# A change to a kernel

A Trainium2 kernel in Tile. Each change is traced through the code before it is run; then its result is given, and at the end why.

## The inputs

From the reference program:

~~~python
kernel_name = 'mk_hybrid_d2_jaxref_r8_a6b881'
~~~

The reference program's inputs, by name, type and shape:

~~~text
L0_attn_a_x: float32 [2, 1024, 128]
L0_attn_a_Wq: float32 [128, 128]
L0_attn_a_bq: float32 [128]
L0_attn_a_Wk: float32 [128, 128]
L0_attn_a_bk: float32 [128]
L0_attn_a_Wv: float32 [128, 128]
L0_attn_a_bv: float32 [128]
L0_attn_a_Wo: float32 [128, 128]
L0_attn_a_bo: float32 [128]
L0_attn_b_wqk: float32 [128, 128]
L0_attn_b_wov: float32 [128, 128]
L0_ffn_gate_w: float32 [8, 128]
L0_ffn_w1: float32 [8, 128, 128]
L0_ffn_b1: float32 [8, 128]
L0_ffn_w2: float32 [8, 128, 128]
L0_ffn_b2: float32 [8, 128]
L0_ffn_w3: float32 [8, 128, 128]
L0_ffn_b3: float32 [8, 128]
L0_ffn_sw1: float32 [256, 128]
L0_ffn_sw2: float32 [256, 128]
L0_ffn_sw3: float32 [128, 256]
L1_attn_a_Wq: float32 [128, 128]
L1_attn_a_bq: float32 [128]
L1_attn_a_Wk: float32 [128, 128]
L1_attn_a_bk: float32 [128]
L1_attn_a_Wv: float32 [128, 128]
L1_attn_a_bv: float32 [128]
L1_attn_a_Wo: float32 [128, 128]
L1_attn_a_bo: float32 [128]
L1_attn_a_pos_emb: float32 [1, 8, 125]
L1_attn_b_qA: float32 [4, 4, 4]
L1_attn_b_qS: float32 [4, 32, 32]
L1_attn_b_qb: float32 [128]
L1_attn_b_kA: float32 [4, 4, 4]
L1_attn_b_kS: float32 [4, 32, 32]
L1_attn_b_kb: float32 [128]
L1_attn_b_vA: float32 [4, 4, 4]
L1_attn_b_vS: float32 [4, 32, 32]
L1_attn_b_vb: float32 [128]
L1_attn_b_oA: float32 [4, 4, 4]
L1_attn_b_oS: float32 [4, 32, 32]
L1_attn_b_ob: float32 [128]
L1_attn_b_g1: float32 [128]
L1_attn_b_b1: float32 [128]
L1_attn_b_g2: float32 [128]
L1_attn_b_b2: float32 [128]
L1_ffn_Wqkv: float32 [6, 128, 3072]
L1_ffn_q_scale: float32 [6, 64]
L1_ffn_k_scale: float32 [6, 64]
L1_ffn_Wo: float32 [6, 1024, 128]
L1_ffn_ln_g: float32 [6, 128]
L1_ffn_ln_b: float32 [6, 128]
L1_ffn_W1: float32 [6, 128, 682]
L1_ffn_b1: float32 [6, 682]
L1_ffn_W2: float32 [6, 341, 128]
L1_ffn_b2: float32 [6, 128]
~~~

## The kernel

This version passes the check below. Parts that the changes do not touch are left out, as marked.

~~~python
import math
from contextlib import ExitStack
import numpy as np
import concourse.bass as bass
import concourse.tile as tile
from concourse import mybir
from concourse.bass import ds, ts
F32 = mybir.dt.float32
BF16 = mybir.dt.bfloat16
AF = mybir.ActivationFunctionType
ALU = mybir.AluOpType
AX = mybir.AxisListType
PSUM = bass.MemoryType.PSUM
P = 128
B, N, D = 2, 1024, 128
T = B * N
NBLK = T // 512
EPS = 1e-5
NEG = -1e30
HEADS, DH, WIN = 16, 8, 64
E = 8
DEPTH, LH, LD, LW = 6, 16, 64, 32
INNER = LH * LD
DI = int(D * 4 * 2 / 3)
QK_SCALE = 8.0
XW = N + 4
NT = N // P
EARLY = ("attn_a0", "ffn0", "attn_b0", "ffn0", "attn_a1")
# ... lines 29 to 34 stand in the diff
        self.cpool = ctx.enter_context(tc.tile_pool(name="const", bufs=1))
        self.small = ctx.enter_context(tc.tile_pool(name="small", bufs=4))
        self.lnp = ctx.enter_context(tc.tile_pool(name="lnp", bufs=2))
        self.xt = [self.cpool.tile([P, 512], F32, tag=f"xt{i}", name=f"xt{i}") for i in range(NBLK)]
        self.ident = self.load("ident", [P, P])
        self.eps = self.cpool.tile([P, 1], F32, tag="eps", name="eps")
        self.nc.gpsimd.memset(self.eps, EPS)
    def load(self, name, shape, pool=None, src=None, eng=None, tag=None):
        pool = pool or self.cpool
        w = pool.tile(shape, F32, tag=tag or name, name=f"{name}_sb")
        (eng or self.nc.sync).dma_start(w, self.t[name] if src is None else src)
        return w
    def load_rows(self, name, n, pool):
        return self.load(name, [P, n], pool, self.t[name].partition_broadcast(P))
    def load_early(self, pool):
        t = self.t
        def get(name):
            return self.load(name, list(t[name].shape), pool)
        self.w = {n: get(n) for n in ("a0", "a0_mask", "f0", "f0_sel", "b0", "b0_mask", "a1")}
        self.w["a0_bv"] = self.load_rows("a0_bv", D, pool)
        self.w["a1_rows"] = self.load_rows("a1_rows", 3 * D, pool)
    def read_x(self):
        nc = self.nc
        with self.tc.tile_pool(name="rx", bufs=2) as sb, self.tc.tile_pool(
            name="rxp", bufs=2, space=PSUM
        ) as ps:
            for b in range(NBLK):
                xn = sb.tile([P, 4, P], F32, tag="xn", name=f"xin{b}")
                nc.sync.dma_start(xn, self.t["x"][ts(b, 512), :].rearrange("(c p) d -> p c d", p=P))
                tp = ps.tile([P, 4, P], F32, tag="tp", name=f"xinp{b}")
                for c in range(4):
                    nc.tensor.transpose(tp[:, c, :], xn[:, c, :], self.ident)
                nc.scalar.copy(self.xt[b], tp.rearrange("p c d -> p (c d)"))
    def write_x(self):
        nc = self.nc
        with self.tc.tile_pool(name="wx", bufs=2) as sb, self.tc.tile_pool(
            name="wxp", bufs=2, space=PSUM
        ) as ps:
            for b in range(NBLK):
                tp = ps.tile([P, 4, P], F32, tag="tp", name=f"xoutp{b}")
                for c in range(4):
                    nc.tensor.transpose(tp[:, c, :], self.xt[b][:, ts(c, P)], self.ident)
                xn = sb.tile([P, 4, P], F32, tag="xn", name=f"xout{b}")
                nc.vector.tensor_copy(xn, tp)
# ... lines 79 to 87 stand in the diff
        mv = self.small.tile([P, 4, 2], F32, tag="ln_mv", name=f"ln_mv_{key}")
        for c in range(4):
            nc.vector.bn_stats(st[:, c, :], tp[:, c, :])
            nc.vector.bn_aggr(mv[:, c, :], st[:, c, :])
        rs = self.small.tile([P, 4], F32, tag="ln_rs", name=f"ln_rs_{key}")
        if by_exp:
            nc.scalar.activation(rs, mv[:, :, 1], AF.Ln, bias=self.eps)
            nc.scalar.activation(rs, rs, AF.Exp, scale=-0.5)
        else:
            nc.scalar.activation(rs, mv[:, :, 1], AF.Sqrt, bias=self.eps)
            nc.vector.reciprocal(rs, rs)
        xn = self.lnp.tile([P, 4, P], F32, tag="ln_xn", name=f"ln_xn_{key}")
        for c in range(4):
            nc.vector.tensor_scalar(
# ... lines 102 to 110 stand in the diff
        if gain is None:
            nc.scalar.copy(dst, flat)
        else:
            nc.scalar.activation(dst, flat, AF.Identity, bias=bias, scale=gain)
    def to_psum(self, ps, tag, src, name, n=4):
        tp = ps.tile([P, 4, P], F32, tag=tag, name=name)
        for c in range(n):
            self.nc.tensor.transpose(tp[:, c, :], src(c), self.ident)
        return tp
    def attn_a0(self, key):
        nc, tc = self.nc, self.tc
        scale = 1.0 / math.sqrt(DH)
        with ExitStack() as ctx:
            wp = ctx.enter_context(tc.tile_pool(name="a0w", bufs=1))
            sb = ctx.enter_context(tc.tile_pool(name="a0s", bufs=2))
            ps = ctx.enter_context(tc.tile_pool(name="a0ps", bufs=2, space=PSUM))
            wp2 = ctx.enter_context(tc.tile_pool(name="a0av", bufs=1, space=PSUM))
            w, bv, mask = self.w["a0"], self.w["a0_bv"], self.w["a0_mask"]
            wqk = w[:, 0:1024].rearrange("p (s g e) -> p s g e", s=2, g=4)
            wv = w[:, 1024:1152]
            wo = w[:, 1152:1664].rearrange("p (g e) -> p g e", g=4)
            bqk = w[:, 1664:1672].rearrange("p (s g) -> p s g", s=2)
            bo = w[:, 1672:1673]
            def blk(b, k):
                return slice(WIN + 512 * k, WIN + 512 * (k + 1))
            xn, qT, kT, v = [], [], [], []
            for b in range(B):
                xn.append(wp.tile([P, WIN + N], F32, tag=f"xn{b}", name=f"a0xn{b}"))
                qT.append(wp.tile([P, 4, N], F32, tag=f"q{b}", name=f"a0q{b}"))
                kT.append(wp.tile([P, 4, WIN + N], F32, tag=f"k{b}", name=f"a0k{b}"))
                v.append(wp.tile([P, N // WIN, D], F32, tag=f"v{b}", name=f"a0v{b}"))
                nc.gpsimd.memset(xn[b][:, 0:WIN], 0.0)
                nc.gpsimd.memset(kT[b][:, :, 0:WIN], 0.0)
            for b in range(B):
                for k in range(2):
                    self.norm(self.xt[2 * b + k], xn[b][:, blk(b, k)], ps, f"{key}_{b}_{k}")
                    for g in range(4):
                        pq = ps.tile([P, 512], F32, tag="sc", name=f"a0pq{b}{k}{g}", bufs=4)
                        nc.tensor.matmul(pq, wqk[:, 0, g, :], xn[b][:, blk(b, k)], start=True, stop=True)
                        nc.scalar.activation(
                            qT[b][:, g, ts(k, 512)], pq, AF.Identity, bias=bqk[:, 0, g : g + 1]
                        )
                        pk = ps.tile([P, 512], F32, tag="sc", name=f"a0pk{b}{k}{g}", bufs=4)
                        nc.tensor.matmul(pk, wqk[:, 1, g, :], xn[b][:, blk(b, k)], start=True, stop=True)
                        nc.vector.tensor_scalar(
                            kT[b][:, g, blk(b, k)], pk, bqk[:, 1, g : g + 1], None, ALU.add
                        )
                    for c4 in range(2 * k, 2 * k + 2):
                        pv = ps.tile([P, 4, D], F32, tag="sc", name=f"a0pv{b}{c4}", bufs=4)
                        for c in range(4):
                            nc.tensor.matmul(
                                pv[:, c, :], xn[b][:, ds(WIN * (4 * c4 + c), 2 * WIN)], wv,
                                start=True, stop=True,
                            )
                        nc.vector.tensor_tensor(
                            v[b][:, ts(c4, 4), :], pv, bv[:, None, :].to_broadcast([P, 4, D]), ALU.add
# ... lines 167 to 170 left out
            for b in range(B):
                for k in range(2):
                    oT = sb.tile([P, 4, 512], F32, tag="oT", name=f"a0oT{b}{k}")
                    for a in range(4 * k, 4 * k + 4):
                        self.chunk_attention(b, a, qT[b], kT[b], v[b], oT[:, :, ts(a - 4 * k, P)], avs[a % 2], mask, scale, sb, ps)
                    y = ps.tile([P, 512], F32, tag="tp", name=f"a0y{b}{k}")
                    for g in range(4):
                        nc.tensor.matmul(y, wo[:, g, :], oT[:, g, :], start=(g == 0), stop=(g == 3))
                    x = self.xt[2 * b + k]
                    nc.vector.scalar_tensor_tensor(x, y, bo, x, ALU.add, ALU.add)
    def chunk_attention(self, b, a, qT, kT, v, oT, av, mask, scale, sb, ps):
        nc = self.nc
        pr = sb.tile([P, 16, P], F32, tag="pr", name=f"a0pr{b}{a}")
        mx = self.small.tile([P, 16], F32, tag="mx16", name=f"a0mx{b}{a}")
        scs = [ps.tile([P, 4, P], F32, tag="sc", name=f"a0sc{b}{a}{j}", bufs=4) for j in range(4)]
        for g in range(4):
            for c in range(2):
                t0 = P * a + WIN * c
                for j in range(4):
                    rows = slice(32 * j, 32 * j + DH)
                    nc.tensor.matmul(
                        scs[j][ts(c, WIN), g, :], qT[rows, g, ds(t0, WIN)], kT[rows, g, ds(t0, 2 * WIN)],
                        start=True, stop=True,
                    )
        for j in range(4):
            s, m = pr[:, ts(j, 4), :], mx[:, ts(j, 4)]
            src = scs[j]
            if a == 0:
                nc.vector.tensor_tensor(s, src, mask[:, None, :].to_broadcast([P, 4, P]), ALU.add)
                src = s
            nc.vector.tensor_reduce(m, src, AX.X, ALU.max)
            nc.vector.tensor_tensor(s, src, m[:, :, None].to_broadcast([P, 4, P]), ALU.subtract)
        nc.scalar.activation(pr, pr, AF.Exp, scale=scale)
        sm = self.small.tile([P, 16], F32, tag="sm16", name=f"a0sm{b}{a}")
        nc.vector.tensor_reduce(sm, pr, AX.X, ALU.add)
        nc.vector.reciprocal(sm, sm)
        nc.gpsimd.tensor_tensor(pr, pr, sm[:, :, None].to_broadcast([P, 16, P]), ALU.mult)
        pT = []
        for j in range(4):
            tp = self.to_psum(ps, "tp", lambda g: pr[:, 4 * j + g, :], f"a0tp{b}{a}{j}")
            t = sb.tile([P, 4, P], F32, tag="pT", name=f"a0pT{b}{a}{j}", bufs=6)
            nc.scalar.copy(t, tp)
            pT.append(t)
        for g in range(4):
            for c in range(2):
                for j in range(4):
                    nc.tensor.matmul(
                        av[ds(32 * j, DH), g, ts(c, WIN)], v[:, 2 * a + c, ts(4 * g + j, DH)],
                        pT[j][:, g, ts(c, WIN)], start=True, stop=True,
# ... lines 220 to 329 stand in the diff
            cp = ctx.enter_context(tc.tile_pool(name="b0c", bufs=1))
            sb = ctx.enter_context(tc.tile_pool(name="b0s", bufs=2))
            ps = ctx.enter_context(tc.tile_pool(name="b0ps", bufs=2, space=PSUM))
            wqk, wov = self.w["b0"][:, 0:D], self.w["b0"][:, D : 2 * D]
            causal = self.w["b0_mask"]
            xn = [cp.tile([P, N], F32, tag=f"xn{b}", name=f"b0xn{b}") for b in range(B)]
            qT = [cp.tile([P, N], F32, tag=f"q{b}", name=f"b0q{b}") for b in range(B)]
            xw = [cp.tile([P, N // P, D], F32, tag=f"xw{b}", name=f"b0xw{b}") for b in range(B)]
            for b in range(B):
                for k in range(2):
                    x = xn[b][:, ts(k, 512)]
                    self.norm(self.xt[2 * b + k], x, ps, f"{key}_{b}_{k}")
                    pq = ps.tile([P, 512], F32, tag="tp", name=f"b0pq{b}{k}")
                    nc.tensor.matmul(pq, wqk, x, start=True, stop=True)
                    nc.scalar.copy(qT[b][:, ts(k, 512)], pq)
                    pw = ps.tile([P, 4, D], F32, tag="tp", name=f"b0pw{b}{k}")
                    for c in range(4):
                        nc.tensor.matmul(pw[:, c, :], x[:, ts(c, P)], wov, start=True, stop=True)
                    nc.vector.tensor_copy(xw[b][:, ts(k, 4), :], pw)
            for b in range(B):
                for i in range(N // P):
                    n = P * (i + 1)
                    sc = ps.tile([P, N], F32, tag="sc", name=f"b0sc{b}{i}")
                    for c in range(0, n, 512):
                        m = min(512, n - c)
                        nc.tensor.matmul(
                            sc[:, ds(c, m)], qT[b][:, ts(i, P)], xn[b][:, ds(c, m)], start=True, stop=True
                        )
                    nc.vector.tensor_tensor(sc[:, ts(i, P)], sc[:, ts(i, P)], causal, ALU.add)
                    mx = self.small.tile([P, 1], F32, tag="bmx", name=f"b0mx{b}{i}")
                    nc.vector.tensor_reduce(mx, sc[:, 0:n], AX.X, ALU.max, negate=True)
                    pr = sb.tile([P, N], F32, tag="pr", name=f"b0pr{b}{i}")
                    sm = self.small.tile([P, 1], F32, tag="bsm", name=f"b0sm{b}{i}")
                    nc.scalar.activation(pr[:, 0:n], sc[:, 0:n], AF.Exp, bias=mx, accum_out=sm)
                    nc.vector.reciprocal(sm, sm)
                    y = ps.tile([P, D], F32, tag="y", name=f"b0y{b}{i}", bufs=1)
                    for c in range(0, i + 1, 4):
                        m = min(4, i + 1 - c)
                        tp = self.to_psum(ps, "tp", lambda j: pr[:, ts(c + j, P)], f"b0tp{b}{i}{c}", m)
                        pT = sb.tile([P, 4, P], F32, tag="pT", name=f"b0pT{b}{i}{c}", bufs=3)
                        nc.vector.tensor_copy(pT[:, 0:m, :], tp[:, 0:m, :])
# ... lines 371 to 374 left out
                    o = sb.tile([P, D], F32, tag="o", name=f"b0o{b}{i}")
                    nc.vector.tensor_scalar(o, y, sm, None, ALU.mult)
                    tp = ps.tile([P, 4, P], F32, tag="tp", name=f"b0to{b}{i}")
                    nc.tensor.transpose(tp[:, 0, :], o, self.ident)
                    x = self.xt[2 * b + i // 4][:, ts(i % 4, P)]
                    nc.vector.tensor_tensor(x, tp[:, 0, :], x, ALU.add)
    def pair_dots(self, sb, qkv, key):
        nc = self.nc
        dots = sb.tile([P, 2, 2, P], F32, tag="dots", name=f"dots_{key}", bufs=1)
        for s in range(2):
            for t in range(2):
                pd = sb.tile([P, 8, P], F32, tag="pd", name=f"pd_{key}_{s}{t}")
                nc.gpsimd.tensor_tensor(
                    pd, qkv[:, ts(s, 8), 0:D], qkv[:, ts(t, 8), D : 2 * D], ALU.mult
                )
                nc.vector.tensor_reduce(
                    dots[:, s, t, :], pd.rearrange("p c (h d) -> p (c h) d", d=DH), AX.X, ALU.add
                )
        return dots
    def pair_mix(self, sb, qkv, weight, key):
        nc = self.nc
        out = sb.tile([P, 16, D], F32, tag="mix", name=f"mix_{key}", bufs=1)
        def split(x):
            return x.rearrange("p c (h d) -> p c h d", d=DH)
        for s in range(2):
            part = sb.tile([P, 8, D], F32, tag="pd", name=f"part_{key}_{s}")
            dst = out[:, ts(s, 8), :]
            for t, (eng, to) in enumerate(((nc.vector, dst), (nc.gpsimd, part))):
                wt = weight(s, t).rearrange("p (c h) -> p c h", h=HEADS)
                eng.tensor_tensor(
                    split(to), split(qkv[:, ts(t, 8), 2 * D : 3 * D]),
                    wt[:, :, :, None].to_broadcast([P, 8, HEADS, DH]), ALU.mult,
                )
            nc.vector.tensor_tensor(dst, dst, part, ALU.add)
        return out
    def attn_a1(self, key):
        nc, tc = self.nc, self.tc
        scale = 1.0 / DH**0.5
        with ExitStack() as ctx:
            cp = ctx.enter_context(tc.tile_pool(name="a1c", bufs=1))
            sb = ctx.enter_context(tc.tile_pool(name="a1s", bufs=2))
            ps = ctx.enter_context(tc.tile_pool(name="a1ps", bufs=2, space=PSUM))
            w, rows = self.w["a1"], self.w["a1_rows"]
            wqkv, wo, bq, bo = w[:, 0:384], w[:, 384:512], w[:, 512:513], w[:, 513:514]
            emb, heads = w[:, 514:517], w[:, 517:533]
            pe = cp.tile([P, 3, HEADS], F32, tag="pe", name="a1pe")
            nc.gpsimd.tensor_tensor(
                pe, emb[:, :, None].to_broadcast([P, 3, HEADS]),
                heads[:, None, :].to_broadcast([P, 3, HEADS]), ALU.mult,
            )
            qkv = cp.tile([P, 16, 3 * D], F32, tag="qkv", name="a1qkv")
            li = cp.tile([P, 3, 16, HEADS], F32, tag="li", name="a1li")
            for k in range(NBLK):
                x = sb.tile([P, 512], F32, tag="xn", name=f"a1xn{k}")
                self.norm(self.xt[k], x, ps, f"{key}_{k}")
                pq = ps.tile([P, 512], F32, tag="pj", name=f"a1pq{k}", bufs=3)
                nc.tensor.matmul(pq, wqkv[:, 0:D], x, start=True, stop=True)
                qT = sb.tile([P, 512], F32, tag="qT", name=f"a1qT{k}")
                nc.scalar.activation(qT, pq, AF.Identity, bias=bq)
# ... lines 434 to 436 left out
                nc.scalar.copy(li[:, :, ts(k, 4), :], pl.rearrange("p c n h -> p n c h"))
                for c in range(4):
                    pj = ps.tile([P, 3 * D], F32, tag="pj", name=f"a1pj{k}{c}", bufs=3)
                    nc.tensor.matmul(pj, x[:, ts(c, P)], wqkv, start=True, stop=True)
                    nc.vector.tensor_tensor(qkv[:, 4 * k + c, :], pj, rows, ALU.add)
            dots = self.pair_dots(sb, qkv, key)
            def tl(name, n=2):
                return cp.tile([P, n, P], F32, tag=name, name=f"a1{name}")
            gate = cp.tile([P, 2, 2, P], F32, tag="gate", name="a1gate")
            nc.scalar.activation(gate, dots, AF.Sigmoid, scale=scale)
            l0, l1, l2 = (li[:, n].rearrange("p (s c) h -> p s (c h)", s=2) for n in range(3))
            d1, d2, pos, over, f0, f1 = (tl(n) for n in ("d1", "d2", "pos", "over", "f0", "f1"))
            nc.vector.tensor_tensor(d1, l1, l0, ALU.subtract)
            nc.vector.tensor_tensor(d2, l2, l1, ALU.subtract)
            nc.vector.tensor_tensor(pos, gate[:, :, 0, :], gate[:, :, 1, :], ALU.add)
            nc.vector.tensor_scalar(over, pos, -1.0, 0.0, ALU.add, ALU.max)
            nc.vector.tensor_scalar_min(pos, pos, 1.0)
            nc.vector.tensor_tensor(f1, d1, gate[:, :, 1, :], ALU.mult)
            nc.vector.tensor_tensor(f1, f1, l0, ALU.add)
            nc.vector.tensor_tensor(f0, d1, pos, ALU.mult)
            nc.vector.tensor_tensor(over, d2, over, ALU.mult)
            nc.vector.tensor_tensor(f0, f0, over, ALU.add)
            nc.vector.tensor_tensor(f0, f0, l0, ALU.add)
            for t, f in enumerate((f0, f1)):
                nc.vector.scalar_tensor_tensor(f, dots[:, :, t, :], scale, f, ALU.mult, ALU.add)
            nc.vector.tensor_tensor(f0, f0, f1, ALU.subtract)
            pr = cp.tile([P, 2, 2, P], F32, tag="pr", name="a1pr")
            nc.scalar.activation(pr[:, 0], f0, AF.Sigmoid)
            nc.scalar.activation(pr[:, 1], f0, AF.Sigmoid, scale=-1.0)
            mix = self.pair_mix(sb, qkv, lambda s, t: pr[:, t, s, :], key)
            for k in range(NBLK):
                tp = self.to_psum(ps, "tp", lambda c: mix[:, 4 * k + c, :], f"a1to{k}")
                oT = sb.tile([P, 512], F32, tag="qT", name=f"a1oT{k}")
                nc.scalar.copy(oT, tp.rearrange("p c t -> p (c t)"))
                y = ps.tile([P, 512], F32, tag="pj", name=f"a1y{k}", bufs=3)
                nc.tensor.matmul(y, wo, oT, start=True, stop=True)
                nc.vector.scalar_tensor_tensor(self.xt[k], y, bo, self.xt[k], ALU.add, ALU.add)
    def attn_b1(self, key):
# ... lines 475 to 478 left out
        with ExitStack() as ctx:
            cp = ctx.enter_context(tc.tile_pool(name="b1c", bufs=1))
            sb = ctx.enter_context(tc.tile_pool(name="b1s", bufs=2))
            ps = ctx.enter_context(tc.tile_pool(name="b1ps", bufs=2, space=PSUM))
            rows = self.load_rows("b1_rows", 3 * D, cp)
            col = self.load("b1_cols", [P, 5], cp)
            fa = self.load("b1_a", [P, 4, 4, 4], cp)
            fs = self.load("b1_s", [P, 4, 4, 32], cp)
            w = cp.tile([P, 4, 4, 32], F32, tag="w", name="b1w")
            for n in range(4):
                to = w if n == 0 else sb.tile([P, 4, 4, 32], F32, tag="wn", name=f"b1w{n}")
                nc.gpsimd.tensor_tensor(
                    to, fa[:, :, n, :, None].to_broadcast([P, 4, 4, 32]),
                    fs[:, :, n, None, :].to_broadcast([P, 4, 4, 32]), ALU.mult,
                )
                if n:
                    nc.gpsimd.tensor_tensor(w, w, to, ALU.add)
            wf = w.rearrange("p m j l -> p (m j l)")
            qn = []
            qkv = cp.tile([P, 16, 3 * D], F32, tag="qkv", name="b1qkv")
            for k in range(NBLK):
                x = sb.tile([P, 512], F32, tag="xn", name=f"b1xn{k}")
                self.norm(self.xt[k], x, ps, f"{key}_{k}")
                xq = cp.tile([P, 512], F32, tag=f"qn{k}", name=f"b1qn{k}")
                self.norm(x, xq, ps, f"{key}_{k}q", col[:, 0:1], col[:, 1:2])
                qn.append(xq)
                for c in range(4):
# ... lines 506 to 510 left out
                    nc.vector.tensor_tensor(qkv[:, 4 * k + c, :], pj, rows, ALU.add)
            qk = qkv[:, :, 0 : 2 * D]
            nc.scalar.activation(qk, qk, AF.Relu)
            dots = self.pair_dots(sb, qkv, key)
            for s in range(2):
                for t in range(2):
                    both = float(sn[s]) * float(sn[t]) + float(cs[s]) * float(cs[t])
                    nc.vector.tensor_scalar_mul(dots[:, s, t, :], dots[:, s, t, :], both)
            z = cp.tile([P, 2, P], F32, tag="z", name="b1z")
            nc.vector.tensor_tensor(z, dots[:, :, 0, :], dots[:, :, 1, :], ALU.add)
            nc.vector.tensor_scalar_max(z, z, 1e-6)
            nc.vector.reciprocal(z, z)
            for t in range(2):
                nc.vector.tensor_tensor(dots[:, :, t, :], dots[:, :, t, :], z, ALU.mult)
            mix = self.pair_mix(sb, qkv, lambda s, t: dots[:, s, t, :], key)
            for k in range(NBLK):
                tp = self.to_psum(ps, "tp", lambda c: mix[:, 4 * k + c, :], f"b1to{k}")
                nc.vector.tensor_tensor(qn[k], tp.rearrange("p c t -> p (c t)"), qn[k], ALU.add)
                o = sb.tile([P, 512], F32, tag="xn", name=f"b1o{k}")
                self.norm(qn[k], o, ps, f"{key}_{k}o", col[:, 2:3], col[:, 3:4])
                y = ps.tile([P, 512], F32, tag="pj", name=f"b1y{k}", bufs=3)
                nc.tensor.matmul(y, wf[:, 3 * D : 4 * D], o, start=True, stop=True)
                nc.vector.scalar_tensor_tensor(o, y, col[:, 4:5], o, ALU.add, ALU.add)
                nc.gpsimd.tensor_tensor(self.xt[k], self.xt[k], o, ALU.add)
# ... lines 535 to 540 stand in the diff
        self.small, self.ident = net.small, net.ident
        nc = self.nc
        def pool(name, bufs, **kw):
            return ctx.enter_context(self.tc.tile_pool(name=f"{name}_{key}", bufs=bufs, **kw))
        cp = pool("f1c", 1)
        self.wp = pool("f1w", 2)
        self.qp = pool("f1q", 2)
        self.sp = pool("f1s", 2)
        self.hp = pool("f1h", 2)
        self.ps = pool("f1ps", 2, space=PSUM)
        self.pj = pool("f1pj", 4, space=PSUM)
        self.cols = net.load("f1_cols", [P, DEPTH, 9], cp)
        mask = net.load("band", [P, 2, 64], cp)
        self.wide = cp.tile([P, 2, 512], BF16, tag="wide", name=f"wide_{key}")
        nc.vector.tensor_copy(
            self.wide.rearrange("p n (h k) -> p n h k", k=64),
            mask[:, :, None, :].to_broadcast([P, 2, 8, 64]),
        )
        self.identb = cp.tile([P, P], BF16, tag="identb", name=f"identb_{key}")
        nc.vector.tensor_copy(self.identb, self.ident)
        self.least = cp.tile([P, 2], F32, tag="least", name=f"least_{key}")
        nc.gpsimd.memset(self.least[:, 0:1], 1e-24)
        nc.gpsimd.memset(self.least[:, 1:2], -1e-24)
        self.x = [
            [cp.tile([P, XW], F32, tag=f"x{b}{n}", name=f"x_{key}_{b}{n}") for n in range(2)]
            for b in range(B)
        ]
        for b in range(B):
            for x in self.x[b]:
                nc.gpsimd.memset(x[64:128, 0:1], 0.0)
        self.w = {}
        self.rot = {}
        self.st = {}
    def run(self):
        nc, net = self.nc, self.net
        self.load_layer(0)
        for b in range(B):
            for k in range(2):
                src = self.hp.tile([P, 512], F32, tag="fxn", name=f"xn_{self.key}_{b}_{k}")
                net.norm(net.xt[2 * b + k], src, self.ps, f"{self.key}_{b}_{k}")
                x = self.x[b][0]
                nc.vector.tensor_copy(x[0:64, ts(k, 512)], src[0:64, :])
                nc.vector.tensor_copy(x[64:128, ds(1 + 512 * k, 512)], src[64:128, :])
        EngineType = mybir.EngineType
        with self.tc.manual_schedule(
            engines={EngineType.PE, EngineType.Activation, EngineType.DVE, EngineType.Pool}
        ):
            nc.scalar.preload_act_table_set(LN_EXP)
            self.turns()
        for b in range(B):
            for k in range(2):
                dst = net.xt[2 * b + k]
                for lo, col in ((0, 0), (64, 1)):
                    rows = slice(lo, lo + 64)
                    nc.vector.tensor_tensor(
                        dst[rows, :], dst[rows, :], self.x[b][0][rows, ds(col + 512 * k, 512)], ALU.add
                    )
    def turns(self):
        last = DEPTH * B * NT
        for n in range(-2, last + 6):
            def do(stage, m, *args):
                if 0 <= m < last:
# ... lines 603 to 625 left out
    def load_layer(self, i):
        nc, t, key = self.nc, self.t, self.key
        w = {}
        w["qkv"] = self.wp.tile([P, 3 * INNER], F32, tag="wqkv", name=f"wqkv_{key}_{i}")
        for c in range(3):
            nc.sync.dma_start(w["qkv"][:, ts(c, INNER)], t["Wqkv"][i, :, ts(c, INNER)])
        w["qks"] = self.wp.tile([P, 4 * LD], F32, tag="qks", name=f"qks_{key}_{i}")
        nc.sync.dma_start(w["qks"], t["qk_scale"][i : i + 1, :].partition_broadcast(P))
        w["o"] = self.wp.tile([P, 8, D], F32, tag="wo", name=f"wo_{key}_{i}")
        nc.sync.dma_start(w["o"], t["Wo"][i].rearrange("(c p) e -> p c e", p=P))
        w["1"] = self.wp.tile([P, 2 * DI], F32, tag="w1", name=f"w1_{key}_{i}", bufs=1)
        nc.sync.dma_start(w["1"], t["W1"][i])
        w["2"] = self.wp.tile([P, 3, D], F32, tag="w2", name=f"w2_{key}_{i}", bufs=1)
# ... lines 639 to 641 left out
    def load_rotary(self, i, half):
        nc = self.nc
        rot = self.wp.tile([P, 4, 4 * LD], F32, tag=f"rot{half}", name=f"rot_{self.key}_{i}_{half}", bufs=1)
        nc.sync.dma_start(rot, self.t["rotary"][:, ts(half, 4), :])
        nc.gpsimd.tensor_tensor(
            rot, rot, self.w[i]["qks"][:, None, :].to_broadcast([P, 4, 4 * LD]), ALU.mult
# ... lines 648 to 650 left out
    def place(m):
        return m // (B * NT), m // NT % B, m % NT
    def name(self, m):
        return "{}_{}_{}_{}".format(self.key, *self.place(m))
# ... lines 655 to 657 left out
        key, half = self.name(m), [P, LH, LD // 2]
# ... lines 659 to 663 left out
        st = self.st[m]
# ... lines 665 to 681 left out
        nc, st, key = self.nc, self.st[m], self.name(m)
# ... lines 683 to 689 left out
        nc, st = self.nc, self.st[m]
        rn = self.small.tile([P, 32], F32, tag="rn", name=f"rn_{self.name(m)}")
        nc.scalar.activation(rn, st["ss"], AF.Relu, bias=self.least[:, 1:2])
        nc.scalar.activation(rn, rn, AF.Ln, bias=self.least[:, 0:1])
        nc.scalar.activation(rn, rn, AF.Exp, scale=-0.5)
# ... lines 695 to 698 left out
    def heads(self, m, s, c):
        nc, qp = self.nc, self.qp
        key, st = self.name(m), self.st[m]
# ... lines 702 to 708 left out
        tp = self.ps.tile([P, 4, P], F32, tag="tp", name=f"tqk_{key}_{s}_{c}")
# ... lines 710 to 719 left out
        key, st = self.name(m), self.st[m]
# ... lines 721 to 742 left out
    def scores(self, m):
        nc = self.nc
        key, st = self.name(m), self.st[m]
# ... lines 746 to 748 left out
        first = 1 if self.place(m)[2] == 0 else 0
# ... lines 750 to 754 left out
        for hp in range(8):
            for c in range(4):
                for j in range(2):
                    rows = slice(64 * j, 64 * j + 64)
# ... lines 759 to 767 left out
    def softmax(self, m):
        nc, key = self.nc, self.name(m)
        p3 = self.st[m]["p"].rearrange("p j h k -> p (j h) k")
        nc.scalar.activation(p3, p3, AF.Exp, scale=QK_SCALE)
# ... lines 772 to 775 left out
    def probabilities(self, m):
        nc = self.nc
        key, st = self.name(m), self.st[m]
        st["pT"] = []
        for j in range(2):
            tp = self.ps.tile([P, 4, P], F32, tag="tp", name=f"tpr_{key}_{j}")
# ... lines 782 to 788 left out
    def outputs(self, m):
        nc = self.nc
        key, st = self.name(m), self.st[m]
        av = [self.ps.tile([P, 4, P], F32, tag="big", name=f"av_{key}_{r}") for r in range(2)]
        for q in range(4):
            for c in range(4):
                for r in range(2):
                    for j in range(2):
                        rows = slice(64 * r, 64 * r + 64)
# ... lines 798 to 806 left out
    def add_to(self, dst, src, y, t0, n, bias=None):
        nc = self.nc
        for lo, col in ((0, t0), (64, 1 + t0)):
            rows = slice(lo, lo + 64)
# ... lines 811 to 819 left out
        st = self.st[m]
# ... lines 821 to 832 left out
    def gated(self, m, part):
        nc, net, hp, ps = self.nc, self.net, self.hp, self.pj
        i, b, a = self.place(m)
        key, st = self.name(m), self.st.setdefault(("f", m), {})
        x0, x1 = self.x[b]
        col, w1, w2 = self.cols[:, i, :], self.w[i]["1"], self.w[i]["2"]
        rows = list(enumerate(FFN_ROWS))
# ... lines 840 to 863 left out
def network(tc, t):
    with ExitStack() as ctx:
        net = Net(ctx, tc, t)
        net.read_x()
        with tc.tile_pool(name="early", bufs=1) as pool:
# ... lines 869 to 913 left out
def _layout(a):
    f = np.float32
    t = {"x": a["L0_attn_a_x"].reshape(T, D)}
    def spread(v):
# ... lines 918 to 929 left out
    w123 = [a[n + w].transpose(2, 0, 1).reshape(D, E * P) for w in ("w1", "w2", "w3")]
    sw3 = a[n + "sw3"].T.reshape(2, P, D).transpose(1, 0, 2).reshape(P, 2 * D)
    desc = np.tile(np.arange(E, 0, -1, dtype=f), (P, 1))
# ... lines 933 to 936 left out
    sel = np.zeros((4, 32, 2, E, D), f)
# ... lines 938 to 967 left out
    b1 = a["L1_ffn_b1"]
# ... lines 969 to 997 left out
~~~

## The check

Each version is built for the chip and then run in the instruction-level simulator with its race detector on. The run must end, and the outputs must be finite and agree with the reference within bounds. A version can fail by a data race, a semaphore race, a deadlock, NaN or inf, wrong values, a read of memory that it has not written, or a refusal by the build. The simulator fills memory that was never written with NaN and refuses most reads of bytes that still belong to an earlier tile. Tile gives a tile its slot at its first write; tiles of one tag take their slots in the order in which the code first writes them, while other ready work may be reordered; a deadlock over slots is found when the kernel is built.

## Change 1, to the kernel above

~~~diff
--- before.py
+++ after.py
@@ -29,6 +29,9 @@
 LATE = ("ffn1", "attn_b1", "ffn1")
 LN_EXP = "natural_log_exp_and_others"
 FFN_ROWS = (P, P, DI - 2 * P)
+ORDERED = {
+    mybir.EngineType.PE, mybir.EngineType.Activation, mybir.EngineType.DVE, mybir.EngineType.Pool,
+}
 class Net:
     def __init__(self, ctx, tc, t):
         self.tc, self.nc, self.t = tc, tc.nc, t
@@ -79,9 +82,9 @@
                 nc.sync.dma_start(self.t["out"][ts(b, 512), :].rearrange("(c p) d -> p c d", p=P), xn)
     def norm(self, src, dst, ps, key, gain=None, bias=None):
         self.norm_out(self.norm_in(src, ps, key), dst, ps, key, gain, bias)
-    def norm_in(self, src, ps, key, tag="tp", by_exp=False):
-        nc = self.nc
-        tp = ps.tile([P, 4, P], F32, tag=tag, name=f"ln_in_{key}")
+    def norm_in(self, src, ps, key, tag="tp", by_exp=False, bufs=None):
+        nc = self.nc
+        tp = ps.tile([P, 4, P], F32, tag=tag, name=f"ln_in_{key}", bufs=bufs)
         for c in range(4):
             nc.tensor.transpose(tp[:, c, :], src[:, ts(c, P)], self.ident)
         st = self.small.tile([P, 4, 6], F32, tag="ln_st", name=f"ln_st_{key}")
@@ -102,9 +105,9 @@
                 xn[:, c, :], tp[:, c, :], mv[:, c, 0:1], rs[:, c : c + 1], ALU.subtract, ALU.mult
             )
         return xn
-    def norm_out(self, xn, dst, ps, key, gain=None, bias=None, tag="tp"):
-        nc = self.nc
-        tq = ps.tile([P, 4, P], F32, tag=tag, name=f"ln_out_{key}")
+    def norm_out(self, xn, dst, ps, key, gain=None, bias=None, tag="tp", bufs=None):
+        nc = self.nc
+        tq = ps.tile([P, 4, P], F32, tag=tag, name=f"ln_out_{key}", bufs=bufs)
         for c in range(4):
             nc.tensor.transpose(tq[:, c, :], xn[:, c, :], self.ident)
         flat = tq.rearrange("p c d -> p (c d)")
@@ -220,110 +223,10 @@
                     )
         nc.scalar.copy(oT, av)
     def ffn0(self, key):
-        nc, tc = self.nc, self.tc
-        NT = T // P
         with ExitStack() as ctx:
-            cp = ctx.enter_context(tc.tile_pool(name=f"f0c_{key}", bufs=1))
-            sb = ctx.enter_context(tc.tile_pool(name=f"f0s_{key}", bufs=3))
-            ps = ctx.enter_context(tc.tile_pool(name=f"f0ps_{key}", bufs=4, space=PSUM))
-            w, wsel = self.w["f0"], self.w["f0_sel"]
-            w123 = w[:, 0 : 3 * E * P].rearrange("p (s e h) -> p s e h", s=3, e=E)
-            o = 3 * E * P
-            sw1, sw2, sw3 = (w[:, ds(o + 256 * i, 256)] for i in range(3))
-            gate = w[:, ds(o + 768, E)]
-            b1, b2 = w[:, ds(o + 776, E)], w[:, ds(o + 784, E)]
-            desc = w[:, ds(o + 792, E)]
-            spread, b3 = wsel[:, 0], wsel[:, 1]
-            xn = []
-            lg = ps.tile([P, NT, E], F32, tag="m", name=f"lg_{key}")
-            for k in range(NBLK):
-                x = cp.tile([P, 512], F32, tag=f"xn{k}", name=f"f0xn_{key}_{k}")
-                self.norm(self.xt[k], x, ps, f"{key}_{k}")
-                for c in range(4):
-                    nc.tensor.matmul(lg[:, 4 * k + c, :], x[:, ts(c, P)], gate, start=True, stop=True)
-                xn.append(x)
-            def tl(name, shape=(P, NT, E)):
-                return cp.tile(list(shape), F32, tag=name, name=f"{name}_{key}")
-            def over_e(v):
-                return v[:, :, None].to_broadcast([P, NT, E])
-            s, m = tl("s"), tl("m", (P, NT))
-            sel4 = tl("sel", (P, NT, 4, 32))
-            nc.gpsimd.memset(sel4, 0.0)
-            nc.vector.tensor_reduce(m, lg, AX.X, ALU.max)
-            nc.vector.tensor_tensor(s, lg, over_e(m), ALU.subtract)
-            nc.scalar.activation(s, s, AF.Exp)
-            nc.vector.tensor_reduce(m, s, AX.X, ALU.add)
-            nc.vector.reciprocal(m, m)
-            nc.vector.tensor_tensor(s, s, over_e(m), ALU.mult)
-            one, two, cand, rest = tl("one"), tl("two"), tl("cand"), tl("rest")
-            dbc = desc[:, None, :].to_broadcast([P, NT, E])
-            for left, hot in ((s, one), (rest, two)):
-                nc.vector.tensor_reduce(m, left, AX.X, ALU.max)
-                nc.vector.tensor_tensor(cand, left, over_e(m), ALU.is_equal)
-                nc.vector.tensor_tensor(cand, cand, dbc, ALU.mult)
-                nc.vector.tensor_reduce(m, cand, AX.X, ALU.max)
-                nc.vector.tensor_tensor(hot, cand, over_e(m), ALU.is_equal)
-                if hot is one:
-                    nc.vector.scalar_tensor_tensor(rest, one, -4.0, s, ALU.mult, ALU.add)
-            nc.vector.tensor_tensor(one, one, two, ALU.add)
-            nc.vector.tensor_tensor(s, one, s, ALU.mult)
-            for v, lo in ((s, 0), (one, E)):
-                nc.vector.tensor_copy(
-                    sel4[:, :, :, lo : lo + E], v[:, :, None, :].to_broadcast([P, NT, 4, E])
-                )
-            for k in range(NBLK):
-                tp = ps.tile([P, 4, P], F32, tag="tp", name=f"f0ts_{key}_{k}")
-                for c in range(4):
-                    nc.tensor.transpose(
-                        tp[:, c, :], sel4[:, 4 * k + c].rearrange("p r e -> p (r e)"), self.ident
-                    )
-                sT = sb.tile([P, 512], F32, tag="sT", name=f"f0sT_{key}_{k}", bufs=2)
-                nc.scalar.copy(sT, tp.rearrange("p c t -> p (c t)"))
-                def bank(name, tag="m"):
-                    return ps.tile([P, 512], F32, tag=tag, name=f"f0{name}_{key}_{k}")
-                def mm(name, l, r):
-                    out = bank(name)
-                    nc.tensor.matmul(out, l, r, start=True, stop=True)
-                    return out
-                yz = bank("yz", "tp")
-                for c in range(2):
-                    p1 = mm(f"s1{c}", sw1[:, ts(c, P)], xn[k])
-                    p2 = mm(f"s2{c}", sw2[:, ts(c, P)], xn[k])
-                    g = sb.tile([P, 512], F32, tag="h", name=f"f0g_{key}_{k}_{c}")
-                    nc.scalar.activation(g, p1, AF.Silu)
-                    nc.vector.tensor_tensor(g, p2, g, ALU.mult)
-                    nc.tensor.matmul(yz, sw3[:, ts(c, P)], g, start=(c == 0), stop=(c == 1))
-                nc.vector.tensor_tensor(self.xt[k], yz, self.xt[k], ALU.add)
-                for e4 in range(0, E, 4):
-                    pb = [bank(f"b{e4}{r}", "tp") for r in range(4)]
-                    for r in range(4):
-                        rows = slice(32 * r, 32 * r + 32)
-                        nc.tensor.matmul(pb[r], spread[rows, e4 + r, :], sT[rows, :], start=True, stop=True)
-                    xe = []
-                    for r in range(4):
-                        x = sb.tile([P, 512], F32, tag="xe", name=f"f0x_{key}_{k}_{e4}_{r}", bufs=6)
-                        nc.vector.tensor_tensor(x, pb[r], xn[k], ALU.mult)
-                        xe.append(x)
-                    for r2 in range(0, 4, 2):
-                        p3 = [bank(f"x3{e4}{r2}{r}") for r in range(2)]
-                        for r in range(2):
-                            rows = slice(32 * (r2 + r), 32 * (r2 + r) + 32)
-                            nc.tensor.matmul(
-                                p3[r], b3[rows, e4 + r2 + r, :], sT[rows, :], start=True, stop=False
-                            )
-                        for r in range(2):
-                            e, x = e4 + r2 + r, xe[r2 + r]
-                            nc.tensor.matmul(p3[r], w123[:, 2, e, :], x, start=False, stop=True)
-                            ph = mm(f"h{e}", w123[:, 0, e, :], x)
-                            h = sb.tile([P, 512], F32, tag="h", name=f"f0h_{key}_{k}_{e}")
-                            nc.scalar.activation(h, ph, AF.Silu, bias=b1[:, e : e + 1])
-                            x3 = sb.tile([P, 512], F32, tag="x3", name=f"f0x3_{key}_{k}_{e}")
-                            nc.scalar.copy(x3, p3[r])
-                            p2 = mm(f"x2{e}", w123[:, 1, e, :], h)
-                            nc.vector.scalar_tensor_tensor(
-                                x3, p2, b2[:, e : e + 1], x3, ALU.add, ALU.mult
-                            )
-                            nc.gpsimd.tensor_tensor(self.xt[k], self.xt[k], x3, ALU.add)
+            experts = Experts(ctx, self, key)
+            with self.tc.manual_schedule(engines=ORDERED):
+                experts.run()
     def attn_b0(self, key):
         nc, tc = self.nc, self.tc
         with ExitStack() as ctx:
@@ -535,6 +438,164 @@
     def ffn1(self, key):
         with ExitStack() as ctx:
             Layers(ctx, self, key).run()
+class Experts:
+    def __init__(self, ctx, net, key):
+        self.net, self.nc, self.key = net, net.nc, key
+        self.cp = ctx.enter_context(net.tc.tile_pool(name=f"f0c_{key}", bufs=1))
+        self.sb = ctx.enter_context(net.tc.tile_pool(name=f"f0s_{key}", bufs=3))
+        self.ps = ctx.enter_context(net.tc.tile_pool(name=f"f0ps_{key}", bufs=1, space=PSUM))
+        w, wsel = net.w["f0"], net.w["f0_sel"]
+        self.w123 = w[:, 0 : 3 * E * P].rearrange("p (s e h) -> p s e h", s=3, e=E)
+        o = 3 * E * P
+        self.sw1, self.sw2, self.sw3 = (w[:, ds(o + 256 * i, 256)] for i in range(3))
+        self.gate = w[:, ds(o + 768, E)]
+        self.b1, self.b2 = w[:, ds(o + 776, E)], w[:, ds(o + 784, E)]
+        self.desc = w[:, ds(o + 792, E)]
+        self.spread, self.b3 = wsel[:, 0], wsel[:, 1]
+        self.xe, self.xs, self.sT, self.h, self.x3 = {}, {}, {}, {}, {}
+    def bank(self, tag, name):
+        bufs = {"b": 4, "x3": 2, "h": 1, "x2": 1}[tag]
+        return self.ps.tile([P, 512], F32, tag=tag, name=f"f0{name}_{self.key}", bufs=bufs)
+    def run(self):
+        self.nc.scalar.preload_act_table_set(LN_EXP)
+        self.lg = self.ps.tile([P, T // P, E], F32, tag="x2", name=f"lg_{self.key}")
+        st = {}
+        for k in range(NBLK + 1):
+            if k < NBLK:
+                st[k] = self.net.norm_in(
+                    self.net.xt[k], self.ps, f"{self.key}_{k}", tag="b", by_exp=True, bufs=4
+                )
+            if k > 0:
+                self.logits(k - 1, st.pop(k - 1))
+        for k, step in enumerate(self.choice()):
+            self.shared(k)
+        for k in range(2):
+            self.to_rows(k)
+        self.spreads(0)
+        self.scaled(0, 2)
+        self.scaled(2, 4)
+        last = NBLK * E
+        for u in range(last + 1):
+            if u < last:
+                self.first(u)
+            if u > 0:
+                self.second(u - 1)
+            if u < last:
+                self.third(u)
+                more = u // 4 * 4 + 4 < last
+                if u % 4 == 1 and more:
+                    self.spreads(u // 4 + 1)
+                    self.scaled(u + 3, u + 5)
+                if u % 4 == 2 and more:
+                    self.scaled(u + 4, u + 6)
+                if u % E == 7 and 1 < u // E + 2 < NBLK:
+                    self.to_rows(u // E + 2)
+    def logits(self, k, xn):
+        nc = self.nc
+        x = self.xs[k] = self.cp.tile([P, 512], F32, tag=f"xn{k}", name=f"f0xn_{self.key}_{k}")
+        self.net.norm_out(xn, x, self.ps, f"{self.key}_{k}", tag="b", bufs=4)
+        for c in range(4):
+            nc.tensor.matmul(self.lg[:, 4 * k + c, :], x[:, ts(c, P)], self.gate, start=True, stop=True)
+    def choice(self):
+        nc, key, lg = self.nc, self.key, self.lg
+        NT = T // P
+        def tl(name, shape=(P, NT, E)):
+            return self.cp.tile(list(shape), F32, tag=name, name=f"{name}_{key}")
+        def over_e(v):
+            return v[:, :, None].to_broadcast([P, NT, E])
+        s, m = tl("s"), tl("m", (P, NT))
+        self.sel4 = tl("sel", (P, NT, 4, 32))
+        nc.gpsimd.memset(self.sel4, 0.0)
+        nc.vector.tensor_reduce(m, lg, AX.X, ALU.max)
+        nc.vector.tensor_tensor(s, lg, over_e(m), ALU.subtract)
+        nc.scalar.activation(s, s, AF.Exp)
+        nc.vector.tensor_reduce(m, s, AX.X, ALU.add)
+        nc.vector.reciprocal(m, m)
+        nc.vector.tensor_tensor(s, s, over_e(m), ALU.mult)
+        yield
+        one, two, cand, rest = tl("one"), tl("two"), tl("cand"), tl("rest")
+        dbc = self.desc[:, None, :].to_broadcast([P, NT, E])
+        for left, hot in ((s, one), (rest, two)):
+            nc.vector.tensor_reduce(m, left, AX.X, ALU.max)
+            nc.vector.tensor_tensor(cand, left, over_e(m), ALU.is_equal)
+            nc.vector.tensor_tensor(cand, cand, dbc, ALU.mult)
+            nc.vector.tensor_reduce(m, cand, AX.X, ALU.max)
+            nc.vector.tensor_tensor(hot, cand, over_e(m), ALU.is_equal)
+            if hot is one:
+                nc.vector.scalar_tensor_tensor(rest, one, -4.0, s, ALU.mult, ALU.add)
+            yield
+        nc.vector.tensor_tensor(one, one, two, ALU.add)
+        nc.vector.tensor_tensor(s, one, s, ALU.mult)
+        for v, lo in ((s, 0), (one, E)):
+            nc.vector.tensor_copy(
+                self.sel4[:, :, :, lo : lo + E], v[:, :, None, :].to_broadcast([P, NT, 4, E])
+            )
+        yield
+    def mm(self, tag, name, l, r):
+        out = self.bank(tag, name)
+        self.nc.tensor.matmul(out, l, r, start=True, stop=True)
+        return out
+    def shared(self, k):
+        nc, xn = self.nc, self.xs[k]
+        gs = []
+        for c in range(2):
+            p1 = self.mm("x3", f"s1{k}{c}", self.sw1[:, ts(c, P)], xn)
+            p2 = self.mm("b", f"s2{k}{c}", self.sw2[:, ts(c, P)], xn)
+            g = self.sb.tile([P, 512], F32, tag="h", name=f"f0g_{self.key}_{k}_{c}")
+            nc.scalar.activation(g, p1, AF.Silu)
+            nc.vector.tensor_tensor(g, p2, g, ALU.mult)
+            gs.append(g)
+        yz = self.bank("h", f"yz{k}")
+        for c in range(2):
+            nc.tensor.matmul(yz, self.sw3[:, ts(c, P)], gs[c], start=(c == 0), stop=(c == 1))
+        nc.vector.tensor_tensor(self.net.xt[k], yz, self.net.xt[k], ALU.add)
+    def to_rows(self, k):
+        tp = self.ps.tile([P, 4, P], F32, tag="b", name=f"f0ts_{self.key}_{k}", bufs=4)
+        for c in range(4):
+            self.nc.tensor.transpose(
+                tp[:, c, :], self.sel4[:, 4 * k + c].rearrange("p r e -> p (r e)"), self.net.ident
+            )
+        sT = self.sT[k] = self.sb.tile([P, 512], F32, tag="sT", name=f"f0sT_{self.key}_{k}", bufs=2)
+        self.nc.scalar.copy(sT, tp.rearrange("p c t -> p (c t)"))
+    def spreads(self, g):
+        sT, e4 = self.sT[g // 2], 4 * (g % 2)
+        for r in range(4):
+            self.xe[4 * g + r] = self.bank("b", f"b{g}{r}")
+        for r in range(4):
+            rows = slice(32 * r, 32 * r + 32)
+            self.nc.tensor.matmul(
+                self.xe[4 * g + r], self.spread[rows, e4 + r, :], sT[rows, :], start=True, stop=True
+            )
+    def scaled(self, lo, hi):
+        for u in range(lo, hi):
+            x = self.sb.tile([P, 512], F32, tag="xe", name=f"f0x_{self.key}_{u}", bufs=8)
+            self.nc.vector.tensor_tensor(x, self.xe[u], self.xs[u // E], ALU.mult)
+            self.xe[u] = x
+    def first(self, u):
+        e = u % E
+        ph = self.mm("h", f"h{u}", self.w123[:, 0, e, :], self.xe[u])
+        h = self.h[u] = self.sb.tile([P, 512], F32, tag="h", name=f"f0h_{self.key}_{u}")
+        self.nc.scalar.activation(h, ph, AF.Silu, bias=self.b1[:, e : e + 1])
+    def third(self, u):
+        nc, e, sT = self.nc, u % E, self.sT[u // E]
+        if u % 2 == 0:
+            for d in range(2):
+                self.x3[u + d] = self.bank("x3", f"x3{u + d}")
+            for d in range(2):
+                r = (e + d) % 4
+                rows = slice(32 * r, 32 * r + 32)
+                nc.tensor.matmul(
+                    self.x3[u + d], self.b3[rows, e + d, :], sT[rows, :], start=True, stop=False
+                )
+        p3 = self.x3[u]
+        nc.tensor.matmul(p3, self.w123[:, 2, e, :], self.xe.pop(u), start=False, stop=True)
+        x = self.x3[u] = self.sb.tile([P, 512], F32, tag="x3", name=f"f0x3_{self.key}_{u}", bufs=4)
+        nc.scalar.copy(x, p3)
+    def second(self, u):
+        nc, e, x3, xt = self.nc, u % E, self.x3.pop(u), self.net.xt[u // E]
+        p2 = self.mm("x2", f"x2{u}", self.w123[:, 1, e, :], self.h.pop(u))
+        nc.vector.scalar_tensor_tensor(x3, p2, self.b2[:, e : e + 1], x3, ALU.add, ALU.mult)
+        nc.gpsimd.tensor_tensor(xt, xt, x3, ALU.add)
 class Layers:
     def __init__(self, ctx, net, key):
         self.net, self.nc, self.tc, self.t, self.key = net, net.nc, net.tc, net.t, key
~~~

### Trace

1. Hunks in order.
- `ORDERED`: the set PE, Activation, DVE, Pool.
- `norm_in`: a `bufs` argument is passed to the PSUM tile `tp`.
- `norm_out`: the same for `tq`.
- `ffn0`: the body is removed and `Experts.run()` runs under `manual_schedule(engines=ORDERED)`.
- `Experts`: PSUM tags b (4), x3 (2), h (1), x2 (1, shared with `lg`); SBUF tags h (3), sT (2), xe (8), x3 (4); dictionaries `xe, xs, sT, h, x3`; a pipelined loop over u = 0..32 with `last` = 4·8 = 32.

2. PSUM space. Each tile is at most [P, 512] fp32, one 2 KiB bank, and `lg` is 16·8·4 = 512 B padded to a bank. The sum is 4+2+1+1 = 8 banks, which is what the Trainium skill's "PSUM — Partial Sum Buffer" gives per partition. It fits exactly. SBUF grows by two xe tiles and one x3 tile, 6 KiB; the total cannot be formed from the printed lines.

3. Norm prologue, tag b. The write order is in0, in1, out0, in2, out1, in3, out2, out3. The fifth tile, out1, needs in0 released; its readers are the DVE `bn_stats` and `tensor_scalar` ops of `norm_in(0)`, earlier in program order. `ln_xn` has 2 slots. xn0 and xn1 are live, `logits(0)` reads xn0 with PE transposes, and only afterwards does `norm_in(2)` write xn2. At most two are live, so no slot cycle forms. `by_exp=True` computes exp(-0.5·ln(var+eps)), the same quantity as Sqrt followed by reciprocal, through a branch already printed in `norm_in`.

4. `lg` and tag x2. The single slot holds `lg` until `tensor_tensor(s, lg, over_e(m), ALU.subtract)` in the first stage of `choice`. The next x2 tile is written in `second(0)`, far later. Each `lg` matmul has `start=True, stop=True` on its own 8 columns; the same skill page says the start flag clears bits and leaves data, so earlier columns survive.

5. `choice` yields once after the softmax, twice in the loop and once at the end: 4 yields, k = 0..3, matching NBLK = 4. The `sel4` copies precede the last yield, so they are issued before `shared(3)` and `to_rows(0)`. In `shared`, the two `p1` tiles use the two x3 slots and are each read by a Silu, `gs` holds 2 of 3 h slots, and `yz` accumulates alone in the h bank. Its DVE reader releases the bank ahead of the next `yz`.

6. Operands. Both GpSimd ops, `memset(self.sel4, 0.0)` and `tensor_tensor(xt, xt, x3, ALU.add)`, are on SBUF, because `third` rebinds `self.x3[u]` to the SBUF copy before `second` pops it. In `second`, `p2` is the only PSUM tensor input of the DVE op. The row-tiled matmuls of `spreads` go to four separate banks and the pair in `third` to two.

7. Prologue of the expert loop. `to_rows(0)` and `to_rows(1)` fill both sT slots. `spreads(0)` binds `xe[0..3]` to four b banks, whose previous holders have been read by then. `scaled(0, 2)` and `scaled(2, 4)` multiply each by `xs[0]` and rebind to SBUF. This block shows the intended cover: the two calls span the group without overlap.

8. Loop by hand, first trips.
- u=0: `first(0)`, `third(0)`, which opens x3 banks 0 and 1 and pops `xe[0]`.
- u=1: `first(1)`, `second(0)`, `third(1)`. `more` is 0+4 < 32, true. `spreads(1)` binds `xe[4..7]` to PSUM. `scaled(4, 6)` handles 4 and 5.
- u=2: `first(2)`, `second(1)`, `third(2)`, then `self.scaled(u + 4, u + 6)` = `scaled(6, 8)`.

The question is whether this range overlaps or leaves a gap. With u=2, u+4 = 6 and u+6 = 8, so the range is 6 and 7, and the group 4..7 is covered once each.

9. Middle and last trips. At u=5, `spreads(2)` uses `sT[1]` with e4 = 0 for `xe[8..11]`; `scaled(8, 10)` follows, and u=6 gives `scaled(10, 12)`, both with `xs[8 // 8]` = `xs[1]`. At u=25, `more` is 28 < 32, so `spreads(7)` uses `sT[3]` with e4 = 4, then `scaled(28, 30)`, and u=26 gives `scaled(30, 32)`. At u=29, 32 < 32 is false and nothing more is spread. u=32 runs only `second(31)`. Every `xe[u]` is an SBUF tile before `first(u)` reads it as a matmul operand.

10. sT timing. `to_rows(u // E + 2)` fires at u=7 (k=2) and u=15 (k=3); at u=23 the value 4 < 4 is false. `sT[2]` is first needed by `spreads(4)` at u=13 and `sT[3]` by `spreads(6)` at u=21, both after their writes. The slot of `sT[0]` goes to `sT[2]` at u=7. The last read of `sT[0]` is the bias matmul pair in `third(6)`, since `third(7)` is odd and only looks the tile up. The slot of `sT[1]` is taken at u=15, after its last read in `third(14)`. The `tp` in `to_rows(2)` needs a b bank; the banks of group 2 were all read by u=6.

11. Slots under the fixed order.
- xe: at u=1 after `scaled(4, 6)` the live tiles are 2..5, and at u=2 they are 3..7, five of 8.
- SBUF h: `h[u-1]` and `h[u]` are live together, two of 3.
- PSUM h: `ph(u)` waits on the Silu of u-1, earlier on ACT.
- x2: `p2(u)` waits on the DVE op of u-1.
- PSUM x3: the pair opened at u=2 needs banks 0 and 1, released by the ACT copies in `third(0)` and `third(1)`.
- SBUF x3: `x3[u]` is consumed one trip later, well inside 4.

Every slot wait points backward in program order, so no cycle forms.

12. Accumulation. Bank x3[1] is started in `third(0)` and finished in `third(1)`. Between them PE writes the x3[0], h and x2 banks, all different banks while x3[1] is live, so its written-bits stay set. The K=32 bias matmul followed by the full matmul into one bank is one accumulation chain on PE; the Trainium skill's "TensorE: Matmul & The Clock Gate" states that matmuls start and end in program order. The row index `r = (e + d) % 4` with expert `e + d` equals the old `r2 + r` with `e4 + r2 + r`.

13. Values and waits. The removed block held no explicit semaphores; Tile derives them from tile accesses. `xt[k]` is read by `norm_in`, updated by `shared(k)`, then by eight Pool adds, the same chain as before. The products h, x3 and x2 use `w123` indices 0, 2 and 1 as before. Silu after the `LN_EXP` preload needs another table set; the Trainium skill's "ScalarE: Activation LUTs" says a compiler pass places a load before each activation that needs one. The caller lines 869 to 913 are left out.

14. Weighing. No fault was found in indices, slots or operand legality. The riskiest new access is the reuse of the `sT[0]` slot in `to_rows(2)`, closed by `if u % 2 == 0:`, which confines sT reads in `third` to even trips, and by `u % E == 7`. The remaining risk is SBUF space and the tolerance of the Ln/Exp path. The forecast is a pass.

Verdict before the run: it passes the check (chance of passing: 82 in 100).

### Result

The version passed the check. It also gave the right result on a Trainium2 chip.

## Why change 1 passed

A near version deadlocked:

~~~text
DeadlockException: Deadlock detected!
Tile f0sT_e1_2_2602 (needed by I-2603, InstTensorCopy from kernel.py::559) is waiting for a slot of tag 'sT' of pool 'f0s_e1' (bufs=2); all of that tag's slots are held by f0sT_e1_0_2508, f0sT_e1_1_2515.
Tile f0h5_e1_2619 (needed by I-2620, InstMatmult from kernel.py::536) is waiting for a slot of tag 'h' of pool 'f0ps_e1' (bufs=1); all of that tag's slots are held by f0h4_e1_2604.
If the tiles on a line above must be live at the same time, raise bufs= for their tag or give some of them another tag.
  line 1055, in kernel: with tile.TileContext(nc) as tc:
~~~

From that version to this one:

~~~diff
--- before.py
+++ after.py
@@ -489,5 +489,5 @@
                 if u % 4 == 2 and more:
                     self.scaled(u + 4, u + 6)
-                if u % E == 3 and 1 < u // E + 2 < NBLK:
+                if u % E == 7 and 1 < u // E + 2 < NBLK:
                     self.to_rows(u // E + 2)
     def logits(self, k, xn):
~~~

The tightest place is the sT tag, allocated in `to_rows` with `bufs=2`. The prologue fills both slots with `sT[0]` and `sT[1]`, so `to_rows(2)` can write only after the last reader of `sT[0]`. Those readers are `spreads(0)`, `spreads(1)` at u=1 and the bias matmuls under `if u % 2 == 0:` in `third` at u=0, 2, 4, 6. The line `if u % E == 7 and 1 < u // E + 2 < NBLK:` issues the write after `third(7)`, past the read at u=6 and ahead of `spreads(4)` at u=13. The call at u=15 likewise follows `third(14)` and precedes `spreads(6)` at u=21.

The near version had `u % E == 3`. Its message shows `f0sT_e1_2_2602` waiting on slots held by `f0sT_e1_0_2508` and `f0sT_e1_1_2515`, and `f0h5_e1_2619` waiting on the single h bank held by `f0h4_e1_2604`. The likely cycle: the copy into `sT[2]`, written as `nc.scalar.copy`, stands before the Silu of `first(4)` in the order `manual_schedule(engines=ORDERED)` fixes; that Silu frees `h4`; the matmul into `h5` waits for it; the PE reads of `sT[0]` in `third(6)` stand behind that matmul.

The rule comes from the code and the message: under a fixed engine order, a write needing a slot must follow the holder's last read when that read waits for work that the order puts behind the write. Tile found this while building, so no program resulted.

The trace in hindsight. Step 10 decided it: the last read of `sT[0]` is in `third(6)` and the slot is retaken at u=7, the line the near version had wrong. Step 11 covered the one-bank h tag that the message also names.

Step 14 overstates the parity test: "confines sT reads in `third` to even trips" is true, but a read in `third(7)` would also precede `to_rows(2)`, which is issued after it; `u % E == 7` alone protects the slot.

Steps 2 and 13 rested on an unformed SBUF total and left-out caller lines. The pass settles space and the Ln/Exp tolerance; the chip run confirms the values there.

To carry over. When a stage is software-pipelined under a fixed engine order, list for each tag with few slots the holder's last read, and check that the write taking its slot, if an ordered engine issues it, is issued after that read and before the new tile's first read.
